# A change to a kernel

A Trainium2 kernel in raw Bass for eight cores. Each change is traced through the code before it is run; then its result is given, and at the end why.

## The inputs

From the reference program:

~~~python
kernel_name = 'mk_hybrid_d1_jaxref_1024_66d51c'
~~~

The reference program's inputs, by name, type and shape, before any split over the cores:

~~~text
L0_attn_a_x: float32 [16, 2048, 1024]
L0_attn_a_Wq: float32 [1024, 1024]
L0_attn_a_bq: float32 [1024]
L0_attn_a_Wk: float32 [1024, 1024]
L0_attn_a_bk: float32 [1024]
L0_attn_a_Wv: float32 [1024, 1024]
L0_attn_a_bv: float32 [1024]
L0_attn_a_Wo: float32 [1024, 1024]
L0_attn_a_bo: float32 [1024]
L0_attn_a_m: float32 [16]
L0_attn_b_time_decay: float32 [1024]
L0_attn_b_time_first: float32 [1024]
L0_attn_b_time_mix_k: float32 [1, 1, 1024]
L0_attn_b_time_mix_v: float32 [1, 1, 1024]
L0_attn_b_time_mix_r: float32 [1, 1, 1024]
L0_attn_b_W_key: float32 [1024, 1024]
L0_attn_b_W_value: float32 [1024, 1024]
L0_attn_b_W_receptance: float32 [1024, 1024]
L0_attn_b_W_output: float32 [1024, 1024]
L0_ffn_gate_w: float32 [16, 1024]
L0_ffn_w1: float32 [16, 1024, 512]
L0_ffn_w2: float32 [16, 512, 1024]
L0_ffn_w3: float32 [16, 1024, 512]
L0_ffn_ws1: float32 [1024, 1024]
L0_ffn_ws2: float32 [1024, 1024]
L0_ffn_ws3: float32 [1024, 1024]
~~~

## The kernel

This version passes the check below. Parts that the changes do not touch are left out, as marked.

~~~python
import numpy as np
from contextlib import ExitStack
import concourse.bass as bass
import concourse.mybir as mybir
from concourse.bass_utils import run_bass_kernel_spmd
F32 = mybir.dt.float32
BF16 = mybir.dt.bfloat16
U32 = mybir.dt.uint32
AF = mybir.ActivationFunctionType
OP = mybir.AluOpType
AX = mybir.AxisListType
D = 1024
NE = 16
# ... lines 14 to 17 left out
DM = D + 80
NSTREAM = 4
NA = 5
# ... lines 21 to 24 left out
KB = 1024
class Tick:
    def __init__(self, sem):
        self.sem = sem
# ... lines 29 to 33 left out
def build_nc(T=2048, NB=2):
    nc = bass.Bass("TRN2", target_bir_lowering=False)
    N = NB * T
    NT = N // 128
    NG = N // 512
    TB = T // 128
    GB = T // 512
    NM = (TOPK * N + NE * (TL - 1)) // TL
    NS = NM * TL
    LOGT = float(np.log(T))
    dram = lambda n, s, dt=F32, **kw: nc.dram_tensor(n, s, dt, **kw).ap()
    ext = lambda n, s, dt=F32: dram(n, s, dt, kind="ExternalInput")
    dx = ext("x", [N, D])
    dout = dram("out", [N, D], kind="ExternalOutput")
    dwq, dwk, dwv, dwo = (ext(n, [128, 8 * D]) for n in ("wq", "wk", "wv", "wo"))
    dwb = [ext(n, [128, 8 * D]) for n in ("wkey", "wval", "wrec", "wout")]
    dws = [ext(n, [128, 8 * D]) for n in ("ws1", "ws3", "ws2")]
    dwe = ext("we", [NE * 128, 12 * D])
    dgw = ext("gw", [128, 8 * NE])
    dpv = ext("pv", [128, 56])
    dbrep = ext("brep", [128, 3 * D])
    dcf = ext("cf", [128, TOK + NT])
    dcb = ext("cb", [128, 384], BF16)
    dselh = ext("selh", [16, D], BF16)
    dcv = ext("cvals", [128, 4])
    XN = [dram(f"xnorm{i}", [N, DM if i % 2 else D], BF16) for i in range(4)]
# ... lines 60 to 65 stand in the diff
    sem = lambda name: es.enter_context(nc.semaphore(name))
    sems = lambda name, k: [sem(f"{name}_{i}") for i in range(k)]
    base = 16 * KB + 128
    at = [base]
    def const(name, shape, dt=F32):
        size = int(np.prod(shape[1:])) * (2 if dt == BF16 else 4)
        t = nc.alloc_sbuf_tensor_at(name, shape, dt, offset=at[0])
        at[0] += -(-size // 32) * 32
# ... lines 74 to 78 left out
    gw = const("gw_s", [128, 8 * NE], BF16)
# ... lines 80 to 89 left out
    rm = const("rm", [128, 8, 80], BF16)
# ... lines 91 to 110 left out
    R1 = base + 17 * KB + 256
    assert at[0] <= R1, at[0]
    R2 = R1 + 64 * KB
    R4 = R2 + 64 * KB
    ZB = 8 * KB + 256
    END = 224 * KB
    def place(name, off, shape, dt=F32):
        size = int(np.prod(shape[1:])) * (2 if dt == BF16 else 4)
        assert off + size <= END, (name, off + size - END)
        return nc.alloc_sbuf_tensor_at(name, shape, dt, offset=off)
    def row(off, *items):
        out = []
        for name, k, shape, dt in items:
            size = -(-int(np.prod(shape[1:])) * (2 if dt == BF16 else 4) // 32) * 32
            out.append([place(f"{name}_{i}", off + i * size, shape, dt) for i in range(k)])
            off += k * size
        return out
    xT = [place(f"xT{g}", R1 + 8 * KB * g, [128, 8, 512], BF16) for g in range(NG)]
    wslot = [place(f"wslot{i}", R2 + 16 * KB * i, [128, 8 * D], BF16) for i in range(4)]
    wk, wv, wo, wq = wslot
    wp = [wv, wk]
    WS = [place(n, R2 + 16 * KB * i, [128, 8 * D], BF16)
          for n, i in (("ws1_s", 2), ("ws3_s", 1), ("ws2_s", 0))]
    ews = [place(f"ews{i}", at, [128, 12 * D], BF16)
           for i, at in enumerate((R2 + 48 * KB, R1, R1 + 32 * KB, R4 + ZB))]
    xTs = [place(f"xTs{i}", R1 + (24 + 32 * i) * KB, [128, 8, 512], BF16) for i in range(2)]
    wkey, wval, wrec, wout = (place(n, R2 + 16 * KB * i, [128, 8 * D], BF16)
                              for i, n in enumerate(("wkey_s", "wval_s", "wrec_s", "wout_s")))
    a_xt, a_xn, a_kb, a_sq, a_kn, a_v, (brep,), a_mt, (zero,) = row(
# ... lines 140 to 143 left out
        ("zero", 1, [128, DM], BF16))
    selh = place("selh", R4 + 60 * KB + 256, [16, D], BF16)
    q_b, q_x = row(R4, ("q_b", 2, [128, 8, 512], BF16), ("q_x", 4, [128, D], F32))
    q_sq, = row(R4 + 32 * KB, ("q_sq", 1, [128, 8, 512], BF16))
    (q_x4,), (q_r,), q_rb, q_xn = row(
        R4 + 48 * KB + 192, ("q_x4", 1, [128, D], F32), ("q_r", 1, [16, 512], F32),
        ("q_rb", 2, [16, 512], BF16), ("q_xn", 2, [128, D], BF16))
    q_x.append(q_x4)
    s_x, s_a, s_sil, s_src, (s_tmp,), (s_R,), (s_te,) = row(
        R4 + ZB, ("s_x", 3, [128, D], F32), ("s_a", 2, [128, 8, 512], BF16),
        ("s_silb", 4, [128, 512], BF16), ("s_src", 5, [128, DM], BF16),
        ("s_tmp", 1, [128, NT * 64], F32), ("s_R", 1, [128, NT * 16], F32),
        ("s_te", 1, [128, 160], F32))
    xsT, m_a, m_sil = row(R4 + ZB + 24 * KB, ("xsT", 6, [128, 8, TL], BF16),
                          ("m_a", 2, [128, 4, TL], BF16), ("m_sil", 4, [128, TL], BF16))
# ... lines 159 to 175 stand in the diff
    for i, v in enumerate([1e-5, LN2_10, CAP]):
        nc.const_aps.register(F32, v, cvals[:, i:i + 1])
# ... lines 178 to 184 stand in the diff
    s_sg = sem("s_sg")
    s_bar = {e: sem("s_bar_" + e) for e in ("pe", "act", "dve", "pool", "sp")}
    s_dve = sem("s_dve_own")
    s_act = sem("s_act_own")
    s_xnT = sems("s_xnT", NG)
    s_xt = sems("s_xt", 3)
    s_st = sem("s_lnstat")
    s_xn = sem("s_xn")
    s_xns = sems("s_xn_stored", 2)
# ... lines 194 to 203 left out
    s_wpd = sem("s_wp_dve")
    s_qps = sem("s_qps")
    s_qsq = sem("s_qsq")
    s_ssps = sem("s_ssps")
    s_ssm = sem("s_ssm")
    s_qr = sem("s_qr")
# ... lines 210 to 217 stand in the diff
    s_rE = sem("s_rE")
    s_asps = sem("s_assign_ps")
    s_asg = sem("s_assign")
    s_sw = sems("s_ws", 3)
    s_sh1 = sem("s_sh1")
    s_sh3 = sem("s_sh3")
    s_ssil = sem("s_ssil")
# ... lines 225 to 236 stand in the diff
    s_we = sems("s_we", NSTREAM)
    s_xsT = sems("s_xsT", 6)
    s_mh = sem("s_mh")
    s_msil = sem("s_msil")
    s_masl = sem("s_masl")
    s_yps = sem("s_yps")
# ... lines 243 to 249 stand in the diff
    s_sv = sem("s_saved")
    s_xg = sem("s_xg")
    s_xg0 = sem("s_xg0")
    s_mixd = sem("s_mixd")
    s_mix = sem("s_mix")
    s_kvr = sem("s_kvr")
# ... lines 256 to 274 left out
    s_cy = sems("s_cy", 4)
    s_cu = sem("s_cu")
    s_cz = sem("s_cz")
    def ln_b(j):
        return 2 * NT + j
    def ln_f(i):
        return 3 * NT + i
    NB4 = NG - NA
    late = [tuple(range(8 + 8 * k if k < 2 else 12 + 4 * k, 12 + 8 * k if k < 2 else 16 + 4 * k))
            for k in range(NB4)]
    is_late = [any(j in r for r in late) for j in range(NT)]
    tiles_c = []
    for j in range(NT):
        before = sum(is_late[:j])
        tiles_c.append(4 * NA + before if is_late[j] else j - before)
    def late_h(j):
        if j < 8:
            return (2 * j, 2 * j + 1)
# ... lines 293 to 303 stand in the diff
            if other != me:
                eng.wait_ge(s_bar[other], n)
    def order(n):
        run = -(-NM // NSTREAM)
        return n % NSTREAM * run + n // NSTREAM
    def loads(f, n):
        return f * len(range(n % NSTREAM, NM, NSTREAM)) + n // NSTREAM + 1
    def stored(eng, L):
        eng.wait_ge(s_xns[L % 2], 16 * (L // 2 + 1))
    def tensor_program(t):
        mm = t.matmul
        def attn_a_kv():
            t.wait_ge(s_wa["wk"], 16)
            for i in range(NT):
# ... lines 318 to 320 left out
                for kv, w in ((0, wk), (1, wv)):
                    J = 2 * i + kv
                    if J == 1:
                        t.wait_ge(s_wa["wv"], 16)
# ... lines 325 to 346 left out
        def fold_wo():
            t.wait_ge(s_wa["wo"], 16)
            for b in range(NB):
                t.wait_ge(s_mt, b + 1)
                for p in range(8):
# ... lines 352 to 357 left out
                    for n in range(2):
                        for h in range(2):
                            r = 64 * h
                            m = mm(ps[r:r + 64, (2 * (J % 3) + n) * 512:(2 * (J % 3) + n + 1) * 512],
                                   a_mt[b][r:r + 64, 64 * p:64 * p + 64],
                                   wo[r:r + 64, p * D + n * 512: p * D + (n + 1) * 512],
# ... lines 364 to 367 left out
        def q_mm(g):
            for p in range(8):
# ... lines 370 to 374 left out
                for kb in range(8):
                    m = mm(bank(Q % 2), wq[:, kb * D + p * 128: kb * D + (p + 1) * 128],
# ... lines 377 to 398 left out
                   start=True, stop=True).then_inc(s_bc, 1)
        def gate(g, xg, out, first):
            for c in range(4):
                for kb in range(8):
                    m = mm(out[:, c * 16:(c + 1) * 16], xg[:, kb, c * 128:(c + 1) * 128],
                           gw[:, kb * 16:(kb + 1) * 16], start=c == 0 and kb == 0, stop=kb == 7,
# ... lines 405 to 412 stand in the diff
                if O >= 2:
                    t.wait_ge(s_x1, O - 1)
                for n in range(2):
                    for kb in range(8):
                        m = mm(bank(4 + 2 * (O % 2) + n),
                               q_b[g % 2][:, kb, c * 128:(c + 1) * 128],
                               wp[g // GB][:, kb * D + n * 512: kb * D + (n + 1) * 512],
# ... lines 420 to 444 left out
        def shared(f, g0, g1):
            ws1, ws3, ws2 = WS
            def src(g):
                return xT[g] if g < NA else xTs[xq(g) % 2]
            def xq(g):
                return g - NA if f == 0 else g - NG + NB4
            def mm1(g):
                if g >= NA:
# ... lines 453 to 465 left out
            def mm2(g):
# ... lines 467 to 469 left out
                for c in range(4):
                    Z = 4 * g + c
                    if Z >= 2:
                        t.wait_ge(s_z, Z - 1)
                    if Z % NT == 1:
                        t.wait_ge(s_asg, 3 * f + 1)
                    for n in range(2):
                        for ib in range(8):
                            m = mm(bank(4 + 2 * (Z % 2) + n),
# ... lines 479 to 492 left out
        def experts(f):
            def mm1(i):
                t.wait_ge(s_xsT[i % 6], 16 * (i // 6 + 1))
                n = i % NM
                t.wait_ge(s_we[n % NSTREAM], 16 * loads(f, n))
                w, x = ews[n % NSTREAM], xsT[i % 6]
                for ib in range(4):
# ... lines 500 to 502 left out
                    for k in range(2):
                        for kb in range(8):
                            c0 = kb * D + k * 512 + ib * 128
                            m = mm(bank(H % 4)[:, k * TL:(k + 1) * TL], w[:, c0:c0 + 128],
# ... lines 507 to 509 left out
            def mm2(i):
                w = ews[i % NM % NSTREAM]
# ... lines 512 to 526 left out
        def attn_b():
            t.wait_ge(s_wb, 16 * 3)
            def kvr(g):
                for p in range(8):
# ... lines 531 to 535 left out
                        t.wait_ge(s_mix, 24 * g + 24)
                    for k, w in enumerate((wkey, wval, wrec)):
                        for kb in range(8):
                            m = mm(bank(3 * (J % 2) + k),
                                   w[:, kb * D + p * 128: kb * D + (p + 1) * 128],
                                   b_mix[k][:, kb, :], start=kb == 0, stop=kb == 7)
# ... lines 542 to 548 stand in the diff
                        O = 8 * g + 2 * c + n
                        if O >= 2:
                            t.wait_ge(s_x3, O - 1)
                        if n == 0 and c == 0 and g > 1:
                            t.wait_ge(s_rL, NG + g - 1)
                        for kb in range(8):
                            m = mm(bank(6 + n), b_y[g % 2][:, kb, c * 128:(c + 1) * 128],
                                   wout[:, kb * D + n * 512: kb * D + (n + 1) * 512],
                                   start=kb == 0, stop=kb == 7)
                        m.then_inc(s_bo, 1)
            def gate_b(g, last):
# ... lines 560 to 563 left out
                gate(g, xn4T, bank(6), g)
            for st in range(NG + 2):
                if st < NG:
                    kvr(st)
                if 1 <= st <= NG:
                    out(st - 1)
                if st >= 2:
                    gate_b(st - 2, min(st, NG))
# ... lines 572 to 575 left out
        shared(0, 0, NA)
# ... lines 577 to 579 left out
        shared(0, NA, NG)
# ... lines 581 to 583 left out
        shared(1, NG, NG + NA)
# ... lines 585 to 587 left out
        shared(1, NG + NA, 2 * NG)
        barrier(t, "pe", 8)
    def scalar_program(s):
        own = Tick(s_act)
        act = s.activation
        def norm(L, x, xn, dst):
            r = lnr[:, 4 * (L % 4):4 * (L % 4) + 4]
            v = mv[:, 4 * (L % 4):4 * (L % 4) + 4]
            s.wait_ge(s_st, L + 1)
            n = own.on(act(r[:, 0:1], v[:, 1:2], AF.Ln, bias=1e-5))
            s.wait_ge(s_act, n)
            n = own.on(act(r[:, 1:2], r[:, 0:1], AF.Exp, scale=-0.5))
            s.wait_ge(s_act, n)
            n = own.on(act(r[:, 2:3], v[:, 2:3], AF.Identity, scale=r[:, 1:2]))
            s.wait_ge(s_act, n)
            if L >= 2:
                stored(s, L - 2)
            act(xn[:, :], x[:, :], AF.Identity, scale=r[:, 1:2], bias=r[:, 2:3]).then_inc(s_xn, 1)
            s.wait_ge(s_xn, L + 1)
            s.dma_start(dst, xn[:, :]).then_inc(s_xns[L % 2], 16)
        def rows(i):
            return slice(i * 128, (i + 1) * 128)
# ... lines 610 to 615 left out
        def attn_a_kv():
            s.wait_ge(s_cv, 16)
            for i in range(8):
                norm(i, a_xt[i % 3], a_xn[i % 2], XN[0][rows(i), :])
            head_scales()
            for i in range(NT):
# ... lines 622 to 630 left out
                if i + 8 < NT:
                    norm(i + 8, a_xt[(i + 8) % 3], a_xn[i % 2], XN[0][rows(i + 8), :])
# ... lines 633 to 644 left out
        def attn_a_out():
# ... lines 646 to 663 left out
            for g in range(NG):
                if g + 1 < NG:
                    q(g + 1)
                for c in range(4):
                    O = 4 * g + c
                    norm(NT + O, q_x[O % 5], q_xn[O % 2], XN[1][rows(O), 0:D])
# ... lines 670 to 672 left out
        def softexp(R):
            s.wait_ge(s_rL, R + 1)
# ... lines 675 to 679 left out
            act(s_sil[H % 4][:, :], bank(2 * (H % 2)), AF.Silu).then_inc(s_ssil, 1)
        def shared(f, g0, g1):
            for H in range(8 * g0, 8 * g1):
                sil_s(H)
        def combine(f):
            for j in range(NT):
# ... lines 686 to 692 stand in the diff
                    H = 4 * i + ib
                    s.wait_ge(s_mh, H + 1)
                    if H >= 4:
                        s.wait_ge(s_masl, H - 3)
                    act(m_sil[ib][:, :], bank(H % 4)[:, 0:TL], AF.Silu).then_inc(s_msil, 1)
            sil(f * NM)
# ... lines 699 to 707 left out
        def attn_b():
            def restore_o(J):
                g, p = J // 8, J % 8
                if p == 0 and g % GB == 0:
                    s.wait_ge(s_st0, g // GB + 1)
# ... lines 713 to 716 left out
                act(b_O[J % 3][:, 0:1], b_st[:, p, 0:1], AF.Identity).then_inc(s_rO, 1)
            def restore_pq(J):
                if J >= 2:
                    s.wait_ge(s_den, J - 1)
                act(b_PQ[J % 2][:, :, 0], b_st[:, J % 8, 1:3], AF.Identity).then_inc(s_rPQ, 1)
            def save(J):
                s.wait_ge(s_sec, J + 1)
                act(b_st[:, J % 8, 0:1], b_O[J % 3][:, 512:513], AF.Identity)
                act(b_st[:, J % 8, 1:3], b_PQ[J % 2][:, :, 512], AF.Identity).then_inc(s_sv, 1)
            def wkv(g):
                for p in range(10):
                    J = 8 * g + p
                    if p < 8:
# ... lines 730 to 734 left out
                        b, aa, ee, er = b_b[J % 3], b_aa[J % 2], b_ee[J % 3], b_er[J % 2]
# ... lines 736 to 751 left out
                    if 1 <= p <= 8:
# ... lines 753 to 755 left out
                        act(b_den[K % 2][:, :], b_den[K % 2][:, :], AF.Ln).then_inc(s_lden, 1)
                    if p >= 2:
                        K = J - 2
                        s.wait_ge(s_lsum, K + 1)
                        act(b_den[K % 2][:, :], b_den[K % 2][:, :], AF.Exp,
                            scale=-1.0).then_inc(s_rec, 1)
# ... lines 762 to 768 stand in the diff
                if 1 <= st <= NG:
                    norm4(st - 1)
                if st >= 2:
                    softexp(NG + st - 2)
        attn_a_kv()
        fold_wo()
        attn_a_out()
        barrier(s, "act", 1)
        shared(0, 0, NA)
# ... lines 778 to 784 left out
        shared(1, NG, NG + NA)
# ... lines 786 to 790 left out
    def vector_program(v):
        own = Tick(s_dve)
        tt_, ts_, stt, red = v.tensor_tensor, v.tensor_scalar, v.scalar_tensor_tensor, v.tensor_reduce
# ... lines 794 to 796 left out
        def stats(L, x):
            st = bst[:, 12 * (L % 2):12 * (L % 2) + 12]
            m = mv[:, 4 * (L % 4):4 * (L % 4) + 4]
            v.bn_stats(st[:, 0:6], x[:, 0:512])
            chain(v.bn_stats(st[:, 6:12], x[:, 512:1024]))
            if L >= 4:
                v.wait_ge(s_xn, L - 3)
            chain(v.bn_aggr(m[:, 0:2], st))
            ts_(m[:, 2:3], m[:, 0:1], -1.0, 0.0, OP.mult, OP.add).then_inc(s_st, 1)
        def head_scales():
            v.wait_ge(s_const, 16 * 4)
            chain(v.tensor_copy(rm[:, :, 64:65], cf[:, PCOL:PCOL + 1]
# ... lines 809 to 815 left out
        def attn_a_kv():
# ... lines 817 to 828 left out
            chain(v.memset(rm[:, :, :], 0.0))
# ... lines 830 to 863 left out
        def attn_a_out():
# ... lines 865 to 876 left out
            def bias(O):
                x = q_x[O % 5]
                v.wait_ge(s_xa[O % 5], 16 * (O // 5 + 1))
# ... lines 880 to 903 left out
        def route(R, g, f, psum):
            v3 = lambda a, b: a.rearrange("p (t e) -> p t e", e=b)
            L, E, S = v3(rL[:, :], 16), v3(rE[:, :], 16), v3(rS[:, :], 16)
            lg = v3(psum[:, 0:64], 16)
            one = lambda a: a.rearrange("p (t o) -> p t o", o=1)
            v.wait_ge(s_gps, R + 1)
            chain(red(r4[:, 0:4], lg, AX.X, OP.max))
            tt_(L, lg, one(r4[:, 0:4]).broadcast_to((128, 4, 16)), OP.subtract).then_inc(s_rL, 1)
            v.wait_ge(s_rE, R + 1)
# ... lines 913 to 928 left out
            keep = rrk[:, :].rearrange("p (a o) -> p a o", o=1).broadcast_to((128, 16, 4))
            chain(tt_(rL[:, :].rearrange("p (a e) -> p a e", e=4),
                      rS[:, :].rearrange("p (a e) -> p a e", e=4), keep, OP.mult))
# ... lines 932 to 940 left out
            oh = OH[:, g * 256:(g + 1) * 256].rearrange("p (t j e) -> p t j e", t=4, j=4)
            ids = rid[:, :].rearrange("p (t j o) -> p t j o", t=4, o=1).broadcast_to((128, 4, 4, 16))
            io = cf[:, IOTA:IOTA + 16].rearrange("p (o k e) -> p o k e", o=1, k=1)
            chain(tt_(oh, ids, io.broadcast_to((128, 4, 4, 16)), OP.is_equal))
            mk = v3(MK[:, g * 64:(g + 1) * 64], 16)
            m2, m3 = v3(rGT[:, :], 16), v3(rEQ[:, :], 16)
# ... lines 947 to 954 stand in the diff
            chain(stt(m3, oh[:, :, 3, :], 3.0, m2, OP.mult, OP.add))
            tt_(row[:, :, 0:16], m3, one(cf[:, TOK + 4 * g:TOK + 4 * g + 4])
                .broadcast_to((128, 4, 16)), OP.add)
            chain(v.tensor_copy(row[:, :, 16:32], S))
            chain(tt_(S, S, row[:, :, 16:32], OP.subtract))
            chain(v.tensor_copy(row[:, :, 32:48], S))
            chain(tt_(S, S, row[:, :, 32:48], OP.subtract))
            v.tensor_copy(row[:, :, 48:64], S).then_inc(s_rm, 1)
# ... lines 963 to 971 left out
        def assign(f):
# ... lines 973 to 1002 left out
            chain(ts_(te, te, float(NE - 1), 0.0, OP.min, OP.add))
# ... lines 1004 to 1008 left out
            chain(v.memset(eq.rearrange("p (s k) -> p s k", s=NSTREAM)[:, :, 0:1], 0.0))
# ... lines 1010 to 1028 left out
        def shared(f, g0, g1):
            assign(f)
            for ib in range(8):
                asl_s(8 * g0 + ib)
            for g in range(g0, g1):
                if g + 1 < g1:
                    for ib in range(8):
# ... lines 1036 to 1053 stand in the diff
                if is_late[j]:
                    Z = f * NT + tiles_c[j]
                    v.wait_ge(s_zps, Z + 1)
                    tt_(x[:, :], x[:, :], bank(4 + 2 * (Z % 2), 2), OP.add).then_inc(s_z, 1)
                    v.wait_ge(s_z, Z + 1)
                v.wait_ge(s_cu, w + 1)
                tt_(x[:, :], x[:, :], y[:, 2 * D:3 * D], OP.add).then_inc(s_cz, 1)
                if f == 0:
                    v.wait_ge(s_cz, w + 1)
                    stats(ln_b(j), x)
# ... lines 1064 to 1100 left out
        def attn_b():
            def first(J):
                p = J % 8
                O, b, ee = b_O[J % 3], b_b[J % 3], b_ee[J % 3]
# ... lines 1105 to 1111 left out
                v.tensor_tensor_scan(O[:, 1:513], wdec[:, p:p + 1].broadcast_to((128, 512)), k,
                                     b_st[:, p, 0:1], OP.add, OP.max).then_inc(s_o, 1)
# ... lines 1114 to 1118 left out
            def second(J):
                p = J % 8
                PQ, b, aa, ee = b_PQ[J % 2], b_b[J % 3], b_aa[J % 2], b_ee[J % 3]
# ... lines 1122 to 1125 left out
                chain(tt_(b_bv[:, :], b[:, :], vv, OP.mult))
# ... lines 1127 to 1129 left out
                tt_(b_num[J % 3][:, :], ee[:, :], vv, OP.mult).then_inc(s_kvrf, 1)
# ... lines 1131 to 1133 left out
                v.tensor_tensor_scan(PQ[:, 0, 1:513], aa[:, :], b_bv[:, :], b_st[:, p, 1:2],
                                     OP.mult, OP.add)
                v.tensor_tensor_scan(PQ[:, 1, 1:513], aa[:, :], b[:, :], b_st[:, p, 2:3],
                                     OP.mult, OP.add).then_inc(s_sec, 1)
            def wkv(g):
                if g % GB == 0:
                    if g > 0:
                        v.wait_ge(s_sv, 8 * g)
                    v.memset(b_st[:, :, 0:1], -1e38)
                    v.memset(b_st[:, :, 1:3], 0.0).then_inc(s_st0, 1)
                    v.wait_ge(s_st0, g // GB + 1)
# ... lines 1145 to 1149 left out
            def mixes(g):
                if g > 0:
                    v.wait_ge(s_kvr, 24 * g)
                for p in range(8):
                    n = 8 * g + p
                    v.wait_ge(s_mixd, n + 1)
                    for k, tm in enumerate((TMK, TMV, TMR)):
                        stt(b_mix[k][:, p, :], b_d[n % 2][:, :], pv[:, tm + p:tm + p + 1],
                            XG[:, p, 15:527], OP.mult, OP.add).then_inc(s_mix, 1)
# ... lines 1159 to 1166 stand in the diff
                        tt_(x[:, n * 512:(n + 1) * 512], x[:, n * 512:(n + 1) * 512],
                            bank(6 + n), OP.add).then_inc(s_x3, 1)
                    v.wait_ge(s_x3, 2 * i + 2)
                    stats(ln_f(i), x)
            mixes(0)
            for st in range(NG + 2):
                if st < NG:
                    wkv(st)
                if 1 <= st <= NG:
                    x3(st - 1)
                if st + 1 < NG:
                    mixes(st + 1)
                if st >= 2:
                    route(NG + st - 2, st - 2, 1, bank(6))
# ... lines 1181 to 1184 left out
        shared(0, 0, NA)
# ... lines 1186 to 1192 left out
        shared(1, NG, NG + NA)
        barrier(v, "dve", 6)
        experts(1)
        barrier(v, "dve", 7)
        combine(1)
        barrier(v, "dve", 8)
    def gpsimd_program(g):
        r_ns, r_we, r_y = (g.alloc_register(n) for n in
                           ("last_sorted_row", "last_weight_row", "last_result"))
# ... lines 1202 to 1210 stand in the diff
            src = XN[1 + 2 * f]
            end = (f + 1) * NT
            def fetch(n):
                if n >= 5:
                    g.wait_ge(s_sc[n % 5], 64 * (n // 5))
                i = n % NT
# ... lines 1217 to 1221 left out
            for n in range(f * NT, end):
                if n + 2 < end:
                    fetch(n + 2)
                g.wait_ge(s_src_ld[n % 5], 16 * (n // 5 + 1))
                for j in range(4):
                    J = 4 * (n % NT) + j
# ... lines 1228 to 1233 stand in the diff
        def experts(f):
            for n in range(NM):
                i = f * NM + n
                for h in range(2):
                    g.wait_ge(s_y[h], i + 1)
                    g.indirect_dma_start(
                        Y, bass.IndirectOffsetOnAxis(yi[i % 4][:, h:h + 1], 0),
                        m_y[2 * h + i % 2][:, :], None, bounds_check=r_y,
# ... lines 1242 to 1248 stand in the diff
            g.memset(XG[:, :, 0:16], 0.0).then_inc(s_xg0, 1)
        def combine(f):
            if f == 0:
                clear()
            for j in range(NT):
                w = f * NT + j
                y = cy[w % 4]
# ... lines 1256 to 1258 left out
                if f == 0 and j == NT - 6:
                    g.wait_ge(s_zps, NT)
                    for w, d in ((wkey, dwb[0]), (wval, dwb[1]), (wrec, dwb[2])):
                        g.dma_start(w[:, :], d).then_inc(s_wb, 16)
        def attn_b():
            def steps(q):
                g.wait_ge(s_xg, 16 * (q + 1))
                for p in range(8):
# ... lines 1267 to 1269 left out
                    g.tensor_tensor(b_d[n % 2][:, :], XG[:, p, 16:528], XG[:, p, 15:527],
                                    OP.subtract).then_inc(s_mixd, 1)
            def wkv(q):
                for p in range(10):
                    J = 8 * q + p
                    if p < 8:
                        O = b_O[J % 3]
# ... lines 1277 to 1280 left out
                        g.tensor_tensor(b_aa[J % 2][:, :], O[:, 0:512], O[:, 1:513],
                                        OP.subtract).then_inc(s_aa, 1)
                    if p >= 2:
# ... lines 1284 to 1286 left out
                        g.tensor_tensor(b_den[K % 2][:, :], b_den[K % 2][:, :], b_er[K % 2][:, :],
                                        OP.add).then_inc(s_lsum, 1)
                    if 1 <= p <= 8:
                        K = J - 1
                        PQ = b_PQ[K % 2]
# ... lines 1292 to 1295 left out
                        g.tensor_tensor(b_num[K % 3][:, :], b_num[K % 3][:, :], PQ[:, 0, 0:512],
                                        OP.add)
                        g.tensor_tensor(b_den[K % 2][:, :], b_ee[K % 3][:, :], PQ[:, 1, 0:512],
                                        OP.add).then_inc(s_den, 1)
                    if p >= 2:
                        K = J - 2
                        g.wait_ge(s_rec, K + 1)
                        if K >= 16:
# ... lines 1304 to 1310 stand in the diff
                    g.wait_ge(s_mix, 24 * (st + 1))
                    clear()
# ... lines 1313 to 1321 stand in the diff
        g.dma_start(wq[:, :], dwq).then_inc(s_wa["wq"], 16)
# ... lines 1323 to 1342 stand in the diff
        barrier(g, "pool", 4)
        attn_b()
        g.wait_ge(s_kvr, 24 * NG)
        for k in range(3):
            g.dma_start(WS[k][:, :], dws[k]).then_inc(s_sw[k], 16)
# ... lines 1348 to 1359 stand in the diff
        barrier(g, "pool", 8)
    def sync_program(sp):
        rows = lambda i: slice(i * 128, (i + 1) * 128)
        zdone = [0]
        def zfill(k):
            while zdone[0] < min(k, NM):
                z = zdone[0]
                for h in range(2):
# ... lines 1368 to 1377 stand in the diff
                    stored(sp, 4 * g + c)
                sp.dma_start_transpose(xT[g][:, :, :],
                                       XN[0][g * 512:(g + 1) * 512, :]).then_inc(s_xnT[g], 16)
            for i in range(3, NT):
                if i >= 3:
                    sp.wait_ge(s_xn, i - 2)
                sp.dma_start(a_xt[i % 3][:, :], dx[rows(i), :]).then_inc(s_xt[i % 3], 16)
# ... lines 1385 to 1393 left out
        def attn_a_out():
            sp.wait_ge(s_mt, NB)
            def load(i):
                if i >= 5:
                    sp.wait_ge(s_xas[i % 5], 16 * (i // 5))
                    sp.wait_ge(s_xn, NT + i - 4)
                sp.dma_start(q_x[i % 5][:, :], dx[rows(i), :]).then_inc(s_xa[i % 5], 16)
            for i in range(4):
                load(i)
            for i in range(NT):
                sp.wait_ge(s_x1, i + 1)
                sp.dma_start(XR[0][rows(i), :], q_x[i % 5][:, :]).then_inc(s_xas[i % 5], 16)
                if i + 4 < NT:
                    load(i + 4)
                zfill(NT - 8 + (NM - NT + 8) * (i + 1) // NT)
                if i % 4 == 3:
                    g = i // 4
                    for c in range(4):
# ... lines 1412 to 1425 stand in the diff
                sp.wait_ge(s_sh3, 8 * (xts(q - 2) + 1))
            sp.dma_start_transpose(xTs[q % 2][:, :, :],
                                   XN[1 + 2 * (g // NG)][g % NG * 512:(g % NG + 1) * 512, 0:D]
# ... lines 1429 to 1464 stand in the diff
                    sp.wait_ge(s_cz, w - 3)
                sp.dma_start(cy[w % 4][:, :].rearrange("p (k d) -> p k d", d=D),
                             Yt[tiles_c[j]]).then_inc(s_cy[w % 4], 16)
            turn(q0)
            for j in range(2):
# ... lines 1470 to 1483 stand in the diff
                    turn(q0 + 2)
                if f == 0 and j == 10:
                    for i in range(4):
# ... lines 1487 to 1494 stand in the diff
        def experts(f):
            def meta(n):
                i = f * NM + n
                r0 = order(n) * TL
                if i >= 4:
                    sp.wait_ge(s_sel, i - 3)
                sp.dma_start(xm[i % 4][:, :, :],
                             XS[r0:r0 + TL, D:DM].rearrange("(h p) m -> p h m", p=128)
# ... lines 1503 to 1518 left out
        def attn_b():
            def tiles(g):
                sp.wait_ge(s_mix, 24 * g)
                if g % GB == 0:
                    sp.wait_ge(s_xg0, g // GB + 1)
                    sp.dma_start_transpose(XG[:, :, 16:528],
                                           XN[2][g * 512:(g + 1) * 512, :]).then_inc(s_xg, 16)
                else:
                    sp.dma_start_transpose(XG[:, :, :],
                                           XN[2][g * 512 - 16:(g + 1) * 512, :]).then_inc(s_xg, 16)
# ... lines 1529 to 1542 stand in the diff
                    sp.wait_ge(s_gps, NG + g)
                sp.dma_start_transpose(xn4T[:, :, :],
# ... lines 1545 to 1562 stand in the diff
        for d, src in ((pv, dpv), (cf, dcf), (cb, dcb), (selh, dselh)):
            sp.dma_start(d[:, :], src).then_inc(s_const, 16)
        attn_a_kv()
        attn_a_out()
        barrier(sp, "sp", 1)
        shared(0, 0, NA)
# ... lines 1569 to 1575 left out
        shared(1, NG, NG + NA)
# ... lines 1577 to 1592 left out
def host_pack(inp, T, N, NM):
# ... lines 1594 to 1596 left out
    m = dict(wq=_pk(f32("attn_a_Wq")), wk=_pk(f32("attn_a_Wk")), wv=_pk(f32("attn_a_Wv")),
             wo=_pk(f32("attn_a_Wo")), wkey=_pk(f32("attn_b_W_key").T),
             wval=_pk(f32("attn_b_W_value").T), wrec=_pk(f32("attn_b_W_receptance").T),
             wout=_pk(f32("attn_b_W_output").T), ws1=_pk(f32("ffn_ws1")),
             ws3=_pk(f32("ffn_ws3")), ws2=_pk(f32("ffn_ws2")), gw=_pk(f32("ffn_gate_w").T))
    w1, w2, w3 = f32("ffn_w1"), f32("ffn_w2"), f32("ffn_w3")
    m["we"] = np.concatenate([np.concatenate(
        [_pk(np.concatenate([w1[e], w3[e]], axis=1)), _pk(w2[e])], axis=1) for e in range(NE)])
# ... lines 1605 to 1614 left out
    NT = N // 128
# ... lines 1616 to 1631 left out
    m.update(cf=cf, cb=cb.astype(bf), cvals=cv, selh=selh.astype(bf))
    return m
def kernel(**inp):
    x = np.asarray(inp["L0_attn_a_x"], dtype=np.float32)
    B, T = x.shape[:2]
    NB = B // 8
    m = host_pack(inp, T, NB * T, (TOPK * NB * T + NE * (TL - 1)) // TL)
# ... lines 1639 to 1649 left out
~~~

## The check

Each version is built for the chip and then run in the instruction-level simulator with its race detector on. The run must end, and the outputs must be finite and agree with the reference within bounds. A version can fail by a data race, a semaphore race, a deadlock, NaN or inf, wrong values, a read of memory that it has not written, or a refusal by the build. The simulator fills memory that was never written with NaN and refuses most reads of bytes that still belong to an earlier tile.

## Change 1, to the kernel above

~~~diff
--- before.py
+++ after.py
@@ -60,6 +60,7 @@
     XR = [dram(f"xres{i}", [N, D]) for i in range(2)]
     XZ = dram("xffn", [N, D])
     X2 = dram("xmid", [N, D])
+    WE = dram("we16", [NE * 128, 12 * D], BF16)
     XS = dram("xsort", [NS, DM], BF16)
     Y = dram("ytok", [TOPK * N, D])
     es = ExitStack()
@@ -159,17 +160,18 @@
     m_y = [place(f"m_y_{i}", R1 + (24, 28, 56, 60)[i] * KB, [128, D], F32) for i in range(4)]
     cy = [place(f"c_y_{i}", at, [128, 4 * D], F32)
           for i, at in enumerate((R1, R1 + 32 * KB, R2 + 48 * KB, R4 + ZB + 32 * KB))]
+    s_x += [place(f"s_x_{i}", R1 + (4 + 4 * i) * KB, [128, D], F32) for i in (3, 4)]
     c_xn = [place(f"c_xn_{i}", R4 + ZB + (48 + 2 * i) * KB, [128, D], BF16) for i in range(2)]
-    b_mix, b_y, b_x2, b_xn, b_num = row(
+    b_mix, b_y, b_x2, b_num = row(
         R1, ("b_mix", 3, [128, 8, 512], BF16), ("b_y", 2, [128, 8, 512], BF16),
-        ("b_x2", 3, [128, D], F32), ("b_xn", 2, [128, D], BF16), ("b_num", 3, [128, 512], F32))
-    (XG,), (xn4T,), b_O, b_PQ, b_d, b_b, b_aa, b_ee, (b_bv,), b_er, b_den, (b_st,) = row(
+        ("b_x2", 4, [128, D], F32), ("b_num", 3, [128, 512], F32))
+    (XG,), (xn4T,), b_O, b_PQ, b_d, b_b, b_aa, b_ee, (b_bv,), b_er, b_den, (b_st,), b_xn = row(
         R4, ("XG", 1, [128, 8, 528], BF16), ("xn4T", 1, [128, 8, 512], BF16),
         ("b_O", 3, [128, 520], F32), ("b_PQ", 2, [128, 2, 520], F32),
         ("b_d", 2, [128, 512], BF16), ("b_b", 3, [128, 512], F32),
         ("b_aa", 2, [128, 512], F32), ("b_ee", 3, [128, 512], F32), ("b_bv", 1, [128, 512], F32),
         ("b_er", 2, [128, 512], F32), ("b_den", 2, [128, 512], F32),
-        ("b_st", 1, [128, 8, 4], F32))
+        ("b_st", 1, [128, 8, 4], F32), ("b_xn", 2, [128, D], BF16))
     ps = es.enter_context(nc.psum_tensor("ps", [128, 8 * 512], F32))
     def bank(i, n=1):
         return ps[:, i * 512:(i + n) * 512]
@@ -178,7 +180,6 @@
     s_const = sem("s_const")
     s_cv = sem("s_cvals")
     s_brep = sem("s_brep")
-    s_gw = sem("s_gw")
     s_wa = {n: sem("s_load_" + n) for n in ("wk", "wv", "wo", "wq")}
     s_zero = sem("s_zero")
     s_zfill = sem("s_zfill")
@@ -210,8 +211,8 @@
     s_qn = sem("s_qn")
     s_bc = sem("s_bc")
     s_ops = sem("s_ops")
-    s_xa = sems("s_xa", 5)
-    s_xas = sems("s_xa_stored", 5)
+    s_xa = sems("s_tile_loaded", 5)
+    s_xas = sems("s_tile_stored", 5)
     s_x1 = sem("s_x1")
     s_gps = sem("s_gps")
     s_rL = sem("s_rL")
@@ -225,12 +226,11 @@
     s_sasl = sem("s_sasl")
     s_zps = sem("s_zps")
     s_z = sem("s_z")
-    s_sx = sems("s_sx", 3)
-    s_sxs = sems("s_sx_stored", 3)
     s_src_ld = sems("s_src", 5)
     s_sc = sems("s_scat", 5)
     s_rm = sem("s_rowmeta")
-    s_rms = sems("s_rowmeta_stored", 2)
+    s_rmp = sems("s_rowmeta_a", 2)
+    s_rms = sems("s_rowmeta_b", 2)
     s_xm = sems("s_xm", 4)
     s_sel = sem("s_sel")
     s_pad = sem("s_pad")
@@ -243,7 +243,7 @@
     s_y = sems("s_y", 2)
     s_yst = sems("s_y_stored", 2)
     s_wb = sem("s_wb")
-    s_wo = sem("s_wout")
+    s_wc = sem("s_copied")
     s_st0 = sem("s_state0")
     s_rO = sem("s_restored_o")
     s_rPQ = sem("s_restored_pq")
@@ -293,11 +293,27 @@
         if 12 <= j < 16:
             return (2 * j - 8, 2 * j - 7)
         return ()
-    UA = 4 * NA + NT
+    CR, BR = 5, 4
     def xts(q):
         return NA + q if q < NB4 else NG + q - NB4
-    def rows_a(k):
-        return len(range(k, NT, 5))
+    USES = (("a", NT, 5), ("s0", 4 * NA, 3), ("c0", NT, CR), ("b", NT, BR), ("s1", 4 * NA, 3), ("c1", NT, CR))
+    RING = {name: size for name, count, size in USES}
+    def ring(stage, i):
+        k, n = i % RING[stage], 0
+        for name, count, size in USES:
+            if name == stage:
+                return k, n + i // size
+            if k < size:
+                n += len(range(k, count, size))
+    def emptied(eng, stage):
+        total = [0] * 5
+        for name, count, size in USES:
+            for k in range(size):
+                total[k] += len(range(k, count, size))
+            if name == stage:
+                break
+        for k in range(RING[stage]):
+            eng.wait_ge(s_xas[k], 16 * total[k])
     def barrier(eng, me, n):
         eng.drain().then_inc(s_bar[me], 1)
         for other in ("pe", "act", "dve", "pool", "sp"):
@@ -405,8 +421,7 @@
                            skip_group_check=True)
             m.then_inc(s_gps, 1)
         def attn_a_out():
-            t.wait_ge(s_wa["wq"], 16)
-            t.wait_ge(s_gw, 16)
+            t.wait_ge(s_wa["wq"], 32)
             t.wait_ge(s_const, 16 * 4)
             def out(g, c):
                 O = 4 * g + c
@@ -542,7 +557,7 @@
                         m.then_inc(s_kvr, 1)
             def out(g):
                 if g == 0:
-                    t.wait_ge(s_wo, 16)
+                    t.wait_ge(s_wa["wo"], 32)
                 t.wait_ge(s_yw, 8 * g + 8)
                 for c in range(4):
                     for n in range(2):
@@ -686,7 +701,7 @@
                 for h in late_h(j):
                     sil_s(8 * (f * NG + NA) + h)
                 if f == 0:
-                    norm(ln_b(j), s_x[(4 * NA + j) % 3], c_xn[j % 2], XN[2][rows(tiles_c[j]), :])
+                    norm(ln_b(j), s_x[j % CR], c_xn[j % 2], XN[2][rows(tiles_c[j]), :])
         def experts(f):
             def sil(i):
                 for ib in range(4):
@@ -762,7 +777,7 @@
             def norm4(g):
                 for c in range(4):
                     i = 4 * g + c
-                    norm(ln_f(i), b_x2[i % 3], b_xn[i % 2], XN[3][rows(i), 0:D])
+                    norm(ln_f(i), b_x2[i % BR], b_xn[i % 2], XN[3][rows(i), 0:D])
             for st in range(NG + 2):
                 if st < NG:
                     wkv(st)
@@ -947,8 +962,8 @@
             tt_(m2, oh[:, :, 0, :], oh[:, :, 1, :], OP.add)
             chain(tt_(m3, oh[:, :, 2, :], oh[:, :, 3, :], OP.add))
             chain(tt_(mk, m2, m3, OP.add))
-            if R >= 2:
-                v.wait_ge(s_rms[R % 2], 16 * (R // 2))
+            if g >= 2:
+                v.wait_ge((s_rms if f else s_rmp)[g % 2], 16 * (g // 2))
             row = rm[:, 4 * (R % 2):4 * (R % 2) + 4, :]
             chain(tt_(S, S, mk, OP.mult))
             chain(stt(m2, oh[:, :, 2, :], 2.0, oh[:, :, 1, :], OP.mult, OP.add))
@@ -1036,18 +1051,18 @@
                         asl_s(8 * (g + 1) + ib)
                 for c in range(4):
                     Z = 4 * g + c
-                    u = f * UA + Z - f * NT
-                    v.wait_ge(s_sx[u % 3], 16 * (u // 3 + 1))
+                    k, n = ring(f"s{f}", Z - f * NT)
+                    v.wait_ge(s_xa[k], 16 * (n + 1))
                     v.wait_ge(s_zps, Z + 1)
-                    tt_(s_x[u % 3][:, :], s_x[u % 3][:, :], bank(4 + 2 * (Z % 2), 2),
+                    tt_(s_x[k][:, :], s_x[k][:, :], bank(4 + 2 * (Z % 2), 2),
                         OP.add).then_inc(s_z, 1)
         def combine(f):
             for j in range(NT):
                 for h in late_h(j):
                     asl_s(8 * (f * NG + NA) + h)
-                u, w = f * UA + 4 * NA + j, f * NT + j
-                x, y = s_x[u % 3], cy[w % 4]
-                v.wait_ge(s_sx[u % 3], 16 * (u // 3 + 1))
+                (k, n), w = ring(f"c{f}", j), f * NT + j
+                x, y = s_x[k], cy[w % 4]
+                v.wait_ge(s_xa[k], 16 * (n + 1))
                 v.wait_ge(s_cy[w % 4], 16 * (w // 4 + 1))
                 chain(tt_(x[:, :], x[:, :], y[:, 0:D], OP.add))
                 chain(tt_(x[:, :], x[:, :], y[:, D:2 * D], OP.add))
@@ -1159,8 +1174,9 @@
             def x3(g):
                 for c in range(4):
                     i = 4 * g + c
-                    x = b_x2[i % 3]
-                    v.wait_ge(s_xa[i % 3], 16 * (rows_a(i % 3) + i // 3 + 1))
+                    k, m = ring("b", i)
+                    x = b_x2[k]
+                    v.wait_ge(s_xa[k], 16 * (m + 1))
                     for n in range(2):
                         O = 2 * i + n
                         v.wait_ge(s_bo, O + 1)
@@ -1202,9 +1218,9 @@
         g.reg_mov(r_ns, NS - 1)
         g.reg_mov(r_we, NE * 128 - 1)
         g.reg_mov(r_y, TOPK * N - 1)
-        def load_expert(n):
+        def load_expert(f, n):
             t = order(n)
-            g.indirect_dma_start(ews[n % NSTREAM][:, :], None, dwe,
+            g.indirect_dma_start(ews[n % NSTREAM][:, :], None, WE if f else dwe,
                                  bass.IndirectOffsetOnAxis(li[:, t:t + 1], 0), bounds_check=r_we,
                                  oob_is_err=False).then_inc(s_we[n % NSTREAM], 16)
         def scatter(f):
@@ -1228,6 +1244,10 @@
                     g.indirect_dma_start(
                         XS, bass.IndirectOffsetOnAxis(pos[:, J:J + 1], 0), s_src[n % 5][:, :], None,
                         bounds_check=r_ns, oob_is_err=False).then_inc(s_sc[n % 5], 16)
+        def carry(q):
+            g.wait_ge(s_rm, q + 1)
+            g.dma_start(XN[1][q * 512:(q + 1) * 512, D:DM].rearrange("(c p) m -> p c m", p=128),
+                        rm[:, 4 * (q % 2):4 * (q % 2) + 4, :]).then_inc(s_rmp[q % 2], 16)
         def scattered(f):
             for k in range(5):
                 g.wait_ge(s_sc[k], 64 * len(range(k, (f + 1) * NT, 5)))
@@ -1242,7 +1262,7 @@
                         oob_is_err=False).then_inc(s_yst[i % 2], 16)
                 if n + NSTREAM < NM:
                     g.wait_ge(s_yps, 2 * i + 2)
-                    load_expert(n + NSTREAM)
+                    load_expert(f, n + NSTREAM)
             for k in range(2):
                 g.wait_ge(s_yst[k], 32 * len(range(k, (f + 1) * NM, 2)))
         def clear():
@@ -1304,7 +1324,11 @@
                             g.wait_ge(s_bo, 8 * (q - 1))
                         g.tensor_tensor(b_y[q % 2][:, K % 8, :], b_num[K % 3][:, :],
                                         b_den[K % 2][:, :], OP.mult).then_inc(s_yw, 1)
-            g.dma_start(wout[:, :], dwb[3]).then_inc(s_wo, 16)
+            def copy(st):
+                for e in range(NE * st // NG, NE * (st + 1) // NG):
+                    r = slice(e * 128, (e + 1) * 128)
+                    g.dma_start(WE[r, :], dwe[r, :]).then_inc(s_wc, 16)
+            g.dma_start(wout[:, :], dwb[3]).then_inc(s_wa["wo"], 16)
             steps(0)
             for st in range(NG):
                 if st + 1 < NG and (st + 1) % GB == 0:
@@ -1313,9 +1337,10 @@
                 wkv(st)
                 if st + 1 < NG:
                     steps(st + 1)
+                copy(st)
         g.dma_start(wk[:, :], dwk).then_inc(s_wa["wk"], 16)
         g.dma_start(wv[:, :], dwv).then_inc(s_wa["wv"], 16)
-        g.dma_start(gw[:, :], dgw).then_inc(s_gw, 16)
+        g.dma_start(gw[:, :], dgw).then_inc(s_wa["wq"], 16)
         g.wait_ge(s_kvps, 8)
         g.dma_start(wo[:, :], dwo).then_inc(s_wa["wo"], 16)
         g.wait_ge(s_kvps, 16)
@@ -1323,20 +1348,26 @@
         g.wait_ge(s_wpa, 4 * NB)
         g.wait_ge(s_wpd, 4 * NB)
         g.dma_start(WS[0][:, :], dws[0]).then_inc(s_sw[0], 16)
+        for q in range(GB - 1):
+            carry(q)
         g.wait_ge(s_ops, 4 * GB)
         g.dma_start(WS[1][:, :], dws[1]).then_inc(s_sw[1], 16)
+        for q in range(GB - 1, NG):
+            carry(q)
+        for k in range(2):
+            g.wait_ge(s_rmp[k], 16 * (NG // 2))
         barrier(g, "pool", 1)
         g.dma_start(WS[2][:, :], dws[2]).then_inc(s_sw[2], 16)
         scatter(0)
         g.wait_ge(s_asg, 3)
-        load_expert(0)
+        load_expert(0, 0)
         g.wait_ge(s_sh3, 8 * 3)
-        load_expert(1)
+        load_expert(0, 1)
         g.wait_ge(s_sh3, 8 * NA)
-        load_expert(2)
+        load_expert(0, 2)
         scattered(0)
         barrier(g, "pool", 2)
-        load_expert(3)
+        load_expert(0, 3)
         experts(0)
         barrier(g, "pool", 3)
         combine(0)
@@ -1348,12 +1379,13 @@
         barrier(g, "pool", 5)
         scatter(1)
         g.wait_ge(s_asg, 6)
-        load_expert(0)
-        load_expert(1)
-        load_expert(2)
+        g.wait_ge(s_wc, 16 * NE)
+        load_expert(1, 0)
+        load_expert(1, 1)
+        load_expert(1, 2)
         scattered(1)
         barrier(g, "pool", 6)
-        load_expert(3)
+        load_expert(1, 3)
         experts(1)
         barrier(g, "pool", 7)
         combine(1)
@@ -1368,10 +1400,10 @@
                     sp.dma_start(XS[z * TL + h * 128:z * TL + (h + 1) * 128, :],
                                  zero[:, :]).then_inc(s_zfill, 16)
                 zdone[0] += 1
-        def carry(R, g, f):
-            sp.wait_ge(s_rm, R + 1)
-            sp.dma_start(XN[1 + 2 * f][g * 512:(g + 1) * 512, D:DM].rearrange("(c p) m -> p c m", p=128),
-                         rm[:, 4 * (R % 2):4 * (R % 2) + 4, :]).then_inc(s_rms[R % 2], 16)
+        def carry(g):
+            sp.wait_ge(s_rm, NG + g + 1)
+            sp.dma_start(XN[3][g * 512:(g + 1) * 512, D:DM].rearrange("(c p) m -> p c m", p=128),
+                         rm[:, 4 * (g % 2):4 * (g % 2) + 4, :]).then_inc(s_rms[g % 2], 16)
         def attn_a_kv():
             def turn(g):
                 for c in range(4):
@@ -1412,14 +1444,8 @@
                         stored(sp, NT + 4 * g + c)
                     sp.dma_start_transpose(xT[g][:, :, :],
                                            XN[1][g * 512:(g + 1) * 512, 0:D]).then_inc(s_xnT[g], 16)
-                if i % 4 == 1 and i > 4:
-                    carry(i // 4 - 1, i // 4 - 1, 0)
-            carry(NG - 1, NG - 1, 0)
-            for k in range(5):
-                sp.wait_ge(s_xas[k], 16 * len(range(k, NT, 5)))
+            emptied(sp, "a")
             sp.wait_ge(s_zfill, 32 * NM)
-            for k in range(2):
-                sp.wait_ge(s_rms[k], 16 * (NG // 2))
         def turn(q):
             g = xts(q)
             if q >= 2:
@@ -1429,36 +1455,36 @@
                                    ).then_inc(s_xnT[q % 2], 16)
         def shared(f, g0, g1):
             def load(z):
-                u = f * UA + z
-                if u >= 3:
-                    sp.wait_ge(s_sxs[u % 3], 16 * (u // 3))
-                sp.dma_start(s_x[u % 3][:, :], XR[f][rows(z), :]).then_inc(s_sx[u % 3], 16)
+                k, n = ring(f"s{f}", z)
+                if z >= 3:
+                    sp.wait_ge(s_xas[k], 16 * n)
+                sp.dma_start(s_x[k][:, :], XR[f][rows(z), :]).then_inc(s_xa[k], 16)
             if f == 1:
                 turn(NB4)
                 turn(NB4 + 1)
             load(0)
             load(1)
             for z in range(4 * NA):
-                u = f * UA + z
+                k, n = ring(f"s{f}", z)
                 sp.wait_ge(s_z, f * NT + z + 1)
-                sp.dma_start(XZ[rows(z), :], s_x[u % 3][:, :]).then_inc(s_sxs[u % 3], 16)
+                sp.dma_start(XZ[rows(z), :], s_x[k][:, :]).then_inc(s_xas[k], 16)
                 if z + 2 < 4 * NA:
                     load(z + 2)
                 if f == 1 and z % 4 == 1 and z // 4 + 2 < NA:
                     turn(NB4 + z // 4 + 2)
-            for k in range(3):
-                sp.wait_ge(s_sxs[k], 16 * len(range(k, f * UA + 4 * NA, 3)))
+            emptied(sp, f"s{f}")
         def combine(f):
             Yt = Y.rearrange("(c k p) d -> c p k d", p=128, k=TOPK)
             dst = X2 if f == 0 else dout
             q0 = f * NG
             def xload(j):
-                u = f * UA + 4 * NA + j
-                sp.wait_ge(s_sxs[u % 3], 16 * (u // 3))
-                if f == 0 and j >= 3:
-                    sp.wait_ge(s_xn, ln_b(j - 3) + 1)
-                sp.dma_start(s_x[u % 3][:, :], (XR[f] if is_late[j] else XZ)[rows(tiles_c[j]), :]
-                             ).then_inc(s_sx[u % 3], 16)
+                k, n = ring(f"c{f}", j)
+                if j >= CR:
+                    sp.wait_ge(s_xas[k], 16 * n)
+                if f == 0 and j >= CR:
+                    sp.wait_ge(s_xn, ln_b(j - CR) + 1)
+                sp.dma_start(s_x[k][:, :], (XR[f] if is_late[j] else XZ)[rows(tiles_c[j]), :]
+                             ).then_inc(s_xa[k], 16)
             def yload(j):
                 w = f * NT + j
                 if w >= 4:
@@ -1470,14 +1496,15 @@
                 xload(j)
                 yload(j)
             turn(q0 + 1)
+            xload(2)
             yload(2)
             yload(3)
             for j in range(NT):
-                u = f * UA + 4 * NA + j
+                k, n = ring(f"c{f}", j)
                 sp.wait_ge(s_cz, f * NT + j + 1)
-                sp.dma_start(dst[rows(tiles_c[j]), :], s_x[u % 3][:, :]).then_inc(s_sxs[u % 3], 16)
-                if j + 2 < NT:
-                    xload(j + 2)
+                sp.dma_start(dst[rows(tiles_c[j]), :], s_x[k][:, :]).then_inc(s_xas[k], 16)
+                if j + 3 < NT:
+                    xload(j + 3)
                 if j + 4 < NT:
                     yload(j + 4)
                 if j == 7:
@@ -1487,8 +1514,7 @@
                         stored(sp, ln_b(i))
                     sp.wait_ge(s_xg0, 1)
                     sp.dma_start_transpose(XG[:, :, 16:528], XN[2][0:512, :]).then_inc(s_xg, 16)
-            for k in range(3):
-                sp.wait_ge(s_sxs[k], 16 * len(range(k, (f + 1) * UA, 3)))
+            emptied(sp, f"c{f}")
             if f == 0:
                 stored(sp, ln_b(NT - 2))
                 stored(sp, ln_b(NT - 1))
@@ -1529,14 +1555,13 @@
             def back(g):
                 for c in range(4):
                     i = 4 * g + c
-                    if i >= 3:
-                        sp.wait_ge(s_xas[i % 3], 16 * (rows_a(i % 3) + i // 3))
-                        sp.wait_ge(s_xn, ln_f(i - 3) + 1)
-                    sp.dma_start(b_x2[i % 3][:, :], X2[rows(i), :]).then_inc(s_xa[i % 3], 16)
-                    if c > 1:
-                        keep(i - 2)
-                keep(4 * g + 2)
-                keep(4 * g + 3)
+                    k, n = ring("b", i)
+                    if i >= BR:
+                        sp.wait_ge(s_xas[k], 16 * n)
+                        sp.wait_ge(s_xn, ln_f(i - BR) + 1)
+                    sp.dma_start(b_x2[k][:, :], X2[rows(i), :]).then_inc(s_xa[k], 16)
+                for c in range(4):
+                    keep(4 * g + c)
                 for c in range(4):
                     stored(sp, ln_f(4 * g + c))
                 if g > 0:
@@ -1545,18 +1570,17 @@
                                        XN[3][g * 512:(g + 1) * 512, 0:D]).then_inc(s_x4T, 16)
             def keep(i):
                 sp.wait_ge(s_x3, 2 * i + 2)
-                sp.dma_start(XR[1][rows(i), :], b_x2[i % 3][:, :]).then_inc(s_xas[i % 3], 16)
+                sp.dma_start(XR[1][rows(i), :], b_x2[i % BR][:, :]).then_inc(s_xas[ring("b", i)[0]], 16)
             for st in range(NG + 2):
                 if st + 1 < NG:
                     tiles(st + 1)
                 if 1 <= st <= NG:
                     back(st - 1)
                 if st >= 2:
-                    carry(NG + st - 2, st - 2, 1)
-            for k in range(3):
-                sp.wait_ge(s_xas[k], 16 * (rows_a(k) + len(range(k, NT, 3))))
+                    carry(st - 2)
+            emptied(sp, "b")
             for k in range(2):
-                sp.wait_ge(s_rms[k], 16 * NG)
+                sp.wait_ge(s_rms[k], 16 * (NG // 2))
         sp.dma_start(cvals[:, :], dcv).then_inc(s_cv, 16)
         for i in range(3):
             sp.dma_start(a_xt[i][:, :], dx[rows(i), :]).then_inc(s_xt[i], 16)
~~~

### Trace

**Step 1. The hunks.**
- A DRAM tensor `WE` (BF16) is added.
- `s_x` gains slots 3 and 4 at R1+16 KB and R1+20 KB. `b_x2` goes from 3 to 4 slots, and `b_xn` moves from the R1 row to the end of the R4 row.
- `s_gw`, `s_sx`, `s_sxs` and `s_wo` go. `gw` now counts on `s_wa["wq"]` and `wout` on `s_wa["wo"]`. `s_wc` and `s_rmp` are new.
- `USES`, `ring` and `emptied` replace `UA` and `rows_a`. All loads and stores of `q_x`, `s_x` and `b_x2` count on `s_xa` / `s_xas`.
- PE waits become 32. ACT indexes `s_x[j % CR]` and `b_x2[i % BR]`.
- DVE: the `route` wait is split between `s_rmp` and `s_rms`, and slots come from `ring`.
- Pool: `load_expert(f, n)`, `carry(q)` for f=0, `copy(st)`, and a wait on `s_wc`.
- Sync: the f=0 carries leave, `xload` runs three ahead, `back` loads four tiles and then keeps four.

Sizes: N=4096, NT=32, NG=8, GB=4, NA=5, NE=16.

**Step 2. Does the R4 row fit?** base=16512, R1=34176, R2=99712, R4=165248, END=229376, so 64128 bytes remain. Sum: XG 8448, xn4T 8192, b_O 6240, b_PQ 8320, b_d 2048, b_b 6144, b_aa 4096, b_ee 6144, b_bv 2048, b_er 4096, b_den 4096, b_st 128 make 60000. With b_xn 4096 that is 64096, which leaves 32 bytes. The R1 row is 24+16+16+6 = 62 KB, under 64, with `b_num` at 56 KB as before. The build has room.

**Step 3. Who else holds the new bytes of `b_xn`, R4+60000 to 64096?** `selh` (61696 to 63744) belongs to attention a. `c_xn` covers 57600 to 61696 and is read by the combine(0) stores. Sync waits `stored(sp, ln_b(NT - 2))` and `stored(sp, ln_b(NT - 1))` there, and the pool reaches `attn_b` through `barrier(g, "pool", 4)`. `s_R` and `s_te` of the next assign reach into this range as well. Every `b_xn` store has been awaited by `stored(sp, ln_f(4 * g + c))` in `back`, ahead of barrier 5. No overlap in time.

**Step 4. The two new `s_x` slots.** They cover R1+16 to R1+24 KB. Neighbours in combine: `cy[0]` is R1 to R1+16 KB, and `xTs[0]` starts at R1+24 KB. `ews[1]` covers R1 to R1+24 KB, but `cy[0]` already overlays it in this phase, and the pool issues expert loads only before barriers 3 and 7. `xT[2]` shares the bytes, yet `src(g)` uses `xT` only for g < 5, in `shared(0, 0, NA)`. `b_mix[2]` follows in attention b. `emptied(sp, "c0")` drains the stores, and ACT's last norms are covered by the final `stored` waits. Free.

**Step 5. Counts of `ring`.** Stage a: slots 0 and 1 take 7 loads, slots 2 to 4 take 6. s0 gives slots 0, 1, 2 another 7, 7, 6.
- c0, j=0: n=14, so DVE waits `s_xa[0]` for 240. Fourteen loads came before, and this is the fifteenth.
- c0, j=4: s0 has no slot 4, n=6, wait 112. Six loads came before.
- c0, j=31: slot 1, n=7+7+6=20, wait 336. Correct.
- b, i=0: slot 0 has 7+7+7=21, wait 352. i=31: slot 3 has 6+6+7=19, and k=3 < 4 adds NT items only in their own stage.

Correction to that last sum: s0 has size 3, so slot 3 gets only a's 6 and c0's 6, hence 12+7=19. The total stands. `emptied` sums through its own stage before it breaks, so it asks for every store issued so far.

**Step 6. Reuse of a slot in combine.** After the store of j, `xload(j + 3)` fills slot (j+3)%5, last held by j−2. For j+3=5 it waits `s_xas[0]` for 16·15: 14 earlier stores and the store of tile 0, already issued at j=0. For f=0 it also waits `s_xn` for `ln_b(0)+1`. Norm follows `stats` through `s_st`, so the DVE reads are covered too. At j=28, `xload(31)` wants tile 26 stored and normed. Can ACT's norm wait on sync? Norm(j−2) sits behind `sil_s` of `late_h(j-2)`. The passing order asked for norm(j−1) at the same point, which is more, and `turn(q0 + 2)` keeps its place at j=7. No cycle appears.

**Step 7. `back(g)` with four loads first.** Tile i≥4 waits `s_xas[k]` for the store of i−4 and `ln_f(i-4)+1`. Both concern group g−1. `back(g-1)` already issued all four keeps, then waited `stored` on all four norms. So the `s_xn` waits are met when `back(g)` begins, the stores that the `s_xas` waits ask for are already issued, and the keeps wait only `s_x3`. ACT's `b_x2[i % BR]` and DVE's k agree. No hang.

**Step 8. Carries on the pool queue: deadlock?** The pool issues carry 0, 1, 2 after `s_wpa` and `s_wpd`, then waits `s_ops` for 16, then issues carry 3 to 7. DVE route(2) waits `s_rmp[0]` ≥ 16 (carry 0), route(3) waits carry 1, and route(4) waits carry 2. All three are ahead of the `s_ops` wait. Route(5) waits carry 3, which needs the output matmuls of groups 0 to 3 only. These precede gate(5), so the wait ends. `rm` parity: R=8+g has g's parity. DVE's f=1 routes 0 and 1 have no wait, but the pool waits both `s_rmp` for 64 before barrier 1, so those bytes are no longer being read. For f=1, `s_rms` ends at 4 carries per slot, 64, equal to `16 * (NG // 2)`.

XN[1] columns D:DM are complete before `scatter(0)`: those waits close it. The concurrent transposes read `0:D` only.

**Step 9. Shared semaphores.** `s_wa["wq"]` gets 16 from `gw` and 16 from `wq`, and PE waits 32, the full total. The Trainium skill's DMA page warns that partial counts of two flying DMAs can mix; a wait for the whole sum is not exposed to that. `s_wa["wo"]`: 16 is waited in `fold_wo`, long before `wout` is issued, then 32 in `out`. Any use inside left-out lines cannot be judged here.

**Step 10. `WE`.** Who writes it before the first read? `copy(st)` takes e = 2·st and 2·st+1 for st 0..7, so 16 copies and 256 on `s_wc`. The pool waits `s_wc` for `16 * NE` = 256 before `load_expert(1, 0)`, and every later f=1 load sits behind it on the same sequencer. All 2048 rows are written, and `r_we` still bounds them. F32 to BF16 is a cast. The skill's DMA page ties casts to the GpSimd queue, and `g.dma_start` is that queue. The f=1 load then needs no cast, into `ews` in BF16. Values round once either way, so results agree with the old path. Row length per copy matches what the indirect load already moved.

**Step 11. s1 start.** Loads 0 to 2 carry no wait. Their slots were last used in c0, and overlaid by attention b, which ends at barrier 5 after `emptied(sp, "b")`. XR[1] is fully stored by that same call. Closed.

**Step 12. Weighing.** No fault has been found. The riskiest new access is the indirect read of `WE`, closed by `g.wait_ge(s_wc, 16 * NE)`. After it come the tight R4 row, 32 bytes inside END, and the pool carries against `s_ops`. What remains is a use of a removed name in unseen lines. The forecast is that the version will pass.

Verdict before the run: it passes the check (chance of passing: 86 in 100).

### Result

The version passed the check. It also gave the right result on a Trainium2 chip.

## Why change 1 passed

A near version failed with a data race:

~~~text
RaceCondition: Single-core race (core 0)
WRITE(s_x_4_183) without proper synchronization with prior op READ(xTs0_108) which is PE instruction #10380, but this WRITE is only synchronized with PE instructions through #10355. The current op is SDMA packets on HWDGE queue of SP (qSPDynamicHW) engines 0,1,2,3,4,5,6,7,8,9,10,11,12,13,14,15 (#487 on engine 0).
Prior Instruction I-11813 :  PE Matmult out=[dt.float32@ps_set+1536:[[4096, 128], [1, 512]]] in=[dt.bfloat16@xTs0_108_set:[[4096, 128], [1, 512]], dt.bfloat16@ws3_s_102_set+640:[[8192, 128], [1, 128]]] start_tensor_calc=True stop_tensor_calc=False tile_size=(128, 128) tile_position=(0, 0) 
[cut]
~~~

From that version to this one:

~~~diff
--- before.py
+++ after.py
@@ -161,5 +161,5 @@
     cy = [place(f"c_y_{i}", at, [128, 4 * D], F32)
           for i, at in enumerate((R1, R1 + 32 * KB, R2 + 48 * KB, R4 + ZB + 32 * KB))]
-    s_x += [place(f"s_x_{i}", R1 + (8 + 4 * i) * KB, [128, D], F32) for i in (3, 4)]
+    s_x += [place(f"s_x_{i}", R1 + (4 + 4 * i) * KB, [128, D], F32) for i in (3, 4)]
     c_xn = [place(f"c_xn_{i}", R4 + ZB + (48 + 2 * i) * KB, [128, D], BF16) for i in range(2)]
     b_mix, b_y, b_x2, b_num = row(
~~~

The place that could most easily have broken is the line `s_x += [place(f"s_x_{i}", R1 + (4 + 4 * i) * KB, [128, D], F32) for i in (3, 4)]`. Each tile is 4 KB, so the two slots take R1+16 to R1+20 KB and R1+20 to R1+24 KB. They fit exactly between `cy[0]`, which ends at R1+16 KB, and `xTs[0]`, which starts at R1+24 KB.

The near version wrote `(8 + 4 * i)`. That puts slot 3 at R1+20 KB and slot 4 at R1+24 to R1+28 KB, inside `xTs[0]`. The message names that pair: a write of `s_x_4_183` on the SP queue against PE instruction I-11813, a Matmult reading `xTs0_108` and `ws3_s_102`.

`xTs` is still live in combine, because `shared` uses `xTs[xq(g) % 2]` for g ≥ NA, and the PSUM results of its late matmuls are consumed there by `sil_s(8 * (f * NG + NA) + h)`. The load of slot 4, `xload(4)`, is issued at j = 1. Its own waits apply only for `j >= CR`, so only the waits ahead of it on the sync queue order it against the PE. The message puts the reported write after PE instructions only through #10355, short of the read at #10380. The rule is the checker's, from the message: a write needs an order after an earlier read of the same bytes. In this version the bytes are disjoint, so none is needed. Which of the two combines raised the report is not printed.

The trace in hindsight. Step 4 decided it: it placed the new slots at R1+16 to R1+24 KB and set them against `cy[0]`, "`xTs[0]` starts at R1+24 KB", `ews[1]`, `xT[2]` and `b_mix[2]`. Recounted, its bounds hold, as do the 64096 bytes of step 2, the counts of step 5 and the totals of steps 8 to 10. The last sentence of step 5 is too wide: `emptied` waits only on the `RING[stage]` slots of its stage, so `emptied(sp, "s0")` leaves out slots 3 and 4, whose stores `emptied(sp, "a")` had already awaited.

Step 12 ranked the read of `WE` as riskiest; the near run shows that the slot placement was the sharper edge. Step 8 rests partly on left-out lines, since the increments of `s_ops` are not printed. The result settles that order, and step 12's doubt about removed names in unseen lines.

To carry over. When a change adds ring slots at hand-computed offsets, work out each slot's first and last byte and compare them with every buffer still live in that phase, including one whose late reads run on into it, as `xTs` does in combine.
